# A change to a kernel

A Trainium2 kernel in raw Bass. Each change is traced through the code before it is run; then its result is given, and at the end why.

## The inputs

From the reference program:

~~~python
kernel_name = 'mk_conv_seq_d1_conv_nhwc768_1b4fcf'
_drawn_inputs = setup_inputs
def setup_inputs(seed: int = 0):
    np.random.seed(seed)
    _w = jnp.asarray
    def _rec_inputs():
        import jax
        import jax.numpy as jnp
        _gk = jax.random.key(seed)
        x = -4.65e-05 + 0.9999 * jax.random.normal(jax.random.fold_in(_gk, 1), (4, 128, 128, 768), jnp.float32)
        return x
    x = _rec_inputs()
    def _L0_conv_setup():
        import jax, jax.numpy as jnp
        import numpy as np
        HIDDEN = 768
        NUM_BLOCKS = 8
        BLOCK = HIDDEN // NUM_BLOCKS
        FACTOR = 1
        LAMBDA = 0.01
        SCALE = 0.02
        def _softshrink(v, lam):
            return jnp.sign(v) * jnp.maximum(jnp.abs(v) - lam, 0.0)
        key = jax.random.key(seed)
        k0, k1, k2, k3, k4 = jax.random.split(key, 5)
        B, H, W, C = (4, 128, 128, HIDDEN)
        x = jax.random.normal(k0, (B, H, W, C), dtype=jnp.float32)
        w1 = SCALE * jax.random.normal(k1, (2, NUM_BLOCKS, BLOCK, BLOCK * FACTOR), dtype=jnp.float32)
        b1 = SCALE * jax.random.normal(k2, (2, NUM_BLOCKS, BLOCK * FACTOR), dtype=jnp.float32)
        w2 = SCALE * jax.random.normal(k3, (2, NUM_BLOCKS, BLOCK * FACTOR, BLOCK), dtype=jnp.float32)
        b2 = SCALE * jax.random.normal(k4, (2, NUM_BLOCKS, BLOCK), dtype=jnp.float32)
        return {'x': x, 'w1': w1, 'b1': b1, 'w2': w2, 'b2': b2}
    _L0_conv_all = _L0_conv_setup()
    _L0_conv_in = {k: v for k, v in _L0_conv_all.items() if k in ('w1', 'b1', 'w2', 'b2', )}
    del _L0_conv_all
    return {
        "x": x,
        "L0_conv_w1": _L0_conv_in["w1"],
        "L0_conv_b1": _L0_conv_in["b1"],
        "L0_conv_w2": _L0_conv_in["w2"],
        "L0_conv_b2": _L0_conv_in["b2"],
    }
def setup_inputs(seed=0):
    import zlib
    import numpy as np
    out = dict(_drawn_inputs(seed))
    spreads = {}
    factors = {'L0_conv_b1': 8.0}
    for name, (base, spread) in spreads.items():
        noise = np.random.default_rng([zlib.crc32(name.encode()), seed]).standard_normal(out[name].shape)
        drawn = base * np.exp(spread * noise) if base else spread * noise
        out[name] = jnp.asarray(drawn.astype(out[name].dtype))
    for name, factor in factors.items():
        out[name] = (out[name] * factor).astype(out[name].dtype)
    return out
~~~

## The kernel

This version passes the check below. Parts that the changes do not touch are left out, as marked.

~~~python
from contextlib import ExitStack
import numpy as np
import concourse.bass as bass
from concourse import mybir
F32 = mybir.dt.float32
F32R = mybir.dt.float32r
ALU = mybir.AluOpType
ACT = mybir.ActivationFunctionType
IMAGES, SIZE, HIDDEN, BLOCKS = 4, 128, 768, 8
BLOCK = HIDDEN // BLOCKS
UNITS = IMAGES * BLOCKS
# ... lines 12 to 21 stand in the diff
THIRD = BLOCK // 3
SPREAD = SIZE // 4
A_ROWS = 4
NA = TILE_ROWS // A_ROWS
CHUNK = 4
NQ = BLOCK // CHUNK
# ... lines 28 to 30 left out
NF = NQ - LATE
F_SLOTS = [(0, HALF + 1), (HALF + 1, SIZE)]
PIECES = [(1, 11), (12, 23), (24, 35), (36, 47)]
NP = len(PIECES)
FOLD_ROWS = 6
NFOLD = 2 * NP
A_ORDER = [g for t in range(NP) for b in range(3) for g in ((t, b), (2 * NP - 1 - t, b))]
# ... lines 38 to 49 left out
def slot_rows():
    rows = [0] * SIZE
# ... lines 52 to 57 left out
def sum_rows(b):
    own = [image_row(j) for j in range(TILE_ROWS)]
    spread = [4 * i + 2 for i in range(SPREAD)]
    last = spread[SPREAD // 2:]
    if b == 0:
        last = last[-1:] + last[:-1]
    return spread[:SPREAD // 2] + own + last
A_ACT = [at for at in range(NA) if at % 2 == 0 or at == NA - 3]
A_DVE = [at for at in range(NA) if at not in A_ACT]
EARLY = 18
INNER = (48, 81)
SEGMENTS = [(0, 0, BLOCK, 0, 0), (0, BLOCK, SIZE, 1, 0), (1, 0, HALF, 1, SIZE - BLOCK), (1, HALF, SIZE, 0, 0),
            (2, 0, BLOCK - HALF, 0, HALF), (2, BLOCK - HALF, SIZE, 1, 0)]
W2_COLUMNS = [tile * 2 * BLOCK for tile, *_ in SEGMENTS]
# ... lines 72 to 77 left out
    even, odd = np.zeros((SIZE, SIZE)), np.zeros((SIZE, SIZE))
# ... lines 79 to 98 left out
def fourier_mlp(nc, x, w1, b1, w2, b2, dft, out):
    with ExitStack() as ctx:
        def sb(name, shape, dtype=F32):
            return ctx.enter_context(nc.sbuf_tensor(name, shape, dtype))
        def sem(name):
            return ctx.enter_context(nc.semaphore(name))
        xs = [sb(f"x{i}", [SIZE, TILE_ROWS, SIZE]) for i in range(2)]
        spectrum = sb("spectrum", [SIZE, SIZE * PITCH])
        U = spectrum[:, :].rearrange("p (s j) -> p s j", j=PITCH)
        whole = [sb(f"whole{i}", [SIZE, 2, SIZE, 2]) for i in range(2)]
        halved = [sb(f"halved{i}", [SIZE, SIZE, 2]) for i in range(2)]
        mixed = [sb(f"mixed{i}", [SIZE, 2, 2, 2 * BLOCK]) for i in range(2)]
        hidden = [sb(f"hidden{i}", [SIZE, 2, 2, SIZE]) for i in range(2)]
        middle = [sb(f"middle{i}", [SIZE, 2, SIZE]) for i in range(2)]
        excess = sb("excess", [SIZE, BLOCK, 8])
        real_kw = sb("real_kw", [SIZE, BLOCK, 6])
        sums_high, sums_low = (sb(f"sums_{x}", [SIZE, RING, SIZE, CHUNK], F32R) for x in ("high", "low"))
        doubled = sb("doubled", [SIZE, FOLD_ROWS, SIZE])
        mats = sb("mats", [SIZE, 7 * SIZE])
        iw_high, iw_low = (sb(f"iw_{x}", [SIZE, 2, SIZE], F32R) for x in ("high", "low"))
        w1_whole = [sb(f"w1_whole{i}", [SIZE, 2, BLOCK]) for i in range(2)]
        w1_halved = [sb(f"w1_halved{i}", [SIZE, 2, BLOCK]) for i in range(2)]
        w2t = [sb(f"w2t{i}", [SIZE, 6 * BLOCK]) for i in range(2)]
# ... lines 122 to 132 stand in the diff
            return psum[0:p, i, 0:n]
# ... lines 134 to 145 stand in the diff
        def bank_d(s):
            pair = psum[:, 4 + 2 * (s % 2):6 + 2 * (s % 2), :].rearrange("p y n -> p (y n)")
            return pair.rearrange("p (q n) -> p q n", q=8)[:, :, 0:BLOCK]
        def rows_d(s):
            return 8 if None not in GROUPS[s] else 6
        def parts_d(s):
            return bank_d(s).rearrange("p q c -> p c q")[:, :, 0:rows_d(s)]
        bank_flip = bank(0, SIZE, 2 * BLOCK).rearrange("p (k c) -> p k c", k=2)
        def bank_e(q):
            return bank(4 + q % E_BANKS).rearrange("p (c h) -> p h c", h=SIZE)
        def bank_f(q):
            return bank(F_BANKS[q % len(F_BANKS)] if q < NF else 2 + q - NF).rearrange("p (h c) -> p h c", c=CHUNK)
        def spread_sums(q):
            first = bank_f(q)[:, 0]
            return bass.AP(first.tensor, first.offset, [first.ap[0], [(SIZE - SPREAD // 2) * CHUNK, 2], [CHUNK, SPREAD // 2], [1, CHUNK]])
        def spread_part(t, q):
            b, c = divmod(q * CHUNK, THIRD)
            second = (MIDDLE, MIDDLE + 2, MIDDLE + 1)[b]
            first = t[:, b, BLOCK + c:BLOCK + c + CHUNK]
            return bass.AP(first.tensor, first.offset, [first.ap[0], [(second - b) * SIZE, 2], [3 * SIZE, SPREAD // 2], [1, CHUNK]])
        x_loaded = [[sem(f"x_loaded{i}_{p}") for p in range(NP)] for i in range(2)]
        half_set, x_halved = sem("half_set"), sem("x_halved")
# ... lines 168 to 174 stand in the diff
        padding_set = sem("padding_set")
        w_negated = sem("w_negated")
        middle_done = sem("middle_done")
        u_zeroed = sem("u_zeroed")
        early_gathered, first_halved = sem("early_gathered"), sem("first_halved")
        whole_gathered, halved_gathered = sem("whole_gathered"), sem("halved_gathered")
        a_done, act_copied, dve_copied = sem("a_done"), sem("act_copied"), sem("dve_copied")
# ... lines 182 to 188 stand in the diff
        pool_steps, dve_sums = sem("pool_steps"), sem("dve_sums")
        unfold_even, unfolded = sem("unfold_even"), sem("unfolded")
        block = ctx.enter_context(nc.Block())
        PAIRS = UNITS // 2
        UNROLL = 2
        PER_IMAGE = BLOCKS // 2
        def channels(m, par):
            return bass.ds((m % PER_IMAGE) * (2 * BLOCK) + par * BLOCK, BLOCK)
        def pixels(t, m, par):
            return t[m // PER_IMAGE].rearrange("h w c -> w h c")[:, :, channels(m, par)]
        def mirrored(t, lo, hi):
            return t[:, TILE_ROWS - hi:TILE_ROWS - lo + 1, :][:, ::-1, :]
        def transfers(t, view, p):
# ... lines 202 to 214 left out
            if p == 0:
                yield t[:, MIDDLE, 0:BLOCK], view[:, HALF]
                yield t[:, MIDDLE, BLOCK:], view[:, SIZE - 2, 0:THIRD]
        TRANSFERS = [14] + [12] * (NP - 1)
        def columns(s):
            return [k for k, kw in enumerate(GROUPS[s]) if kw is not None]
        def first_parts(lo, hi):
            j = 2 + 2 * GROUPS[0][0]
            return U[:, lo:hi, j:j + 8].rearrange("p s (y c r) -> p c y s r", y=2, c=2)
        def pairs(s):
            return 1 if GROUPS[s][1] is None else 2
        def evict_views(g):
            (t, b), (own, spread) = g, group_slots(*g)
            j = 2 if t < NP else 4
            third = U[b * THIRD:(b + 1) * THIRD, spread:spread + A_ROWS, j:j + SIZE]
# ... lines 230 to 258 stand in the diff
                    sp.dma_start(image, tile).then_inc(x_stored[par][p], 16)
            sp.dma_start(mats[:, :], dft[:, 0:7 * SIZE]).then_inc(mats_loaded, 16)
            sp.dma_start(excess[:, :, :].rearrange("p a b -> p (a b)")[:, 0:2 * SIZE],
# ... lines 262 to 271 stand in the diff
                        if p < NP:
                            store_piece(m, par, p)
                        if p > 0:
# ... lines 275 to 281 stand in the diff
            for par in range(2):
                for p in range(NP):
                    sp.wait_ge(x_stored[par][p], PAIRS * (16 * TRANSFERS[p]))
        @block.gpsimd
        def _(pool):
            def fold(m, par):
                t = xs[par]
                steps = (m * 2 + par - 1) * (2 * NFOLD)
                for i in range(NFOLD):
                    lo, hi = max(i * FOLD_ROWS, 1), i * FOLD_ROWS + (FOLD_ROWS - 1)
                    if i % 2 == 0:
                        pool.wait_ge(x_loaded[par][i // 2], (m + 1) * (16 * TRANSFERS[i // 2]))
                    up, down, twice = t[:, lo:hi + 1, :], mirrored(t, lo, hi), doubled[:, 0:hi + 1 - lo]
# ... lines 295 to 302 left out
                    pool.tensor_tensor(up, up, down, ALU.add).then_inc(pool_steps, 1)
                    pool.wait_ge(pool_steps, steps + 2 * (i + 1))
                    if i == 0:
                        pool.tensor_tensor(odd, t[:, 0, BLOCK:], twice_odd, ALU.subtract)
# ... lines 307 to 313 stand in the diff
            pool.wait_ge(half_set, 1)
            halve(0, 0)
            fold(0, 1)
            with pool.Fori(1, PAIRS) as m:
# ... lines 318 to 323 left out
        def _(act):
            def gather_whole(s):
                w, j = whole[s % 2], 2 + 2 * GROUPS[s][0]
                if s == REAL:
                    re, im = (U[:, :, j:j + 2].rearrange("p s k -> p k s") for j in (2, SIZE + 2))
                    act.activation(w[0:BLOCK, :, :, 0], re[0:BLOCK], ACT.Copy)
                    act.activation(w[BLOCK:SIZE, :, :, 0], im[HALF:BLOCK], ACT.Copy).then_inc(whole_gathered, 1)
                elif s == 0:
                    act.activation(w[0:BLOCK, :, slice(*INNER)], first_parts(*INNER)[0:BLOCK, 0], ACT.Copy).then_inc(whole_gathered, 1)
                elif GROUPS[s][3] is None:
# ... lines 334 to 336 left out
                    act.activation(w[BLOCK:SIZE, 1, :, 0], U[HALF:BLOCK, :, j + 5], ACT.Copy).then_inc(whole_gathered, 1)
                else:
                    parts = U[:, :, j:j + 8].rearrange("p s (y c r) -> p c y s r", y=2, c=2)
                    act.activation(w[0:BLOCK], parts[0:BLOCK, 0], ACT.Copy)
                    act.activation(w[BLOCK:SIZE], parts[HALF:BLOCK, 1], ACT.Copy).then_inc(whole_gathered, 1)
            def gather_halved(s):
                h, j = halved[s % 2], 2 + 2 * GROUPS[s][0]
                if s == REAL:
                    im = U[:, :, SIZE + 2:SIZE + 4].rearrange("p s k -> p k s")
                    act.activation(h[0:HALF, :, 0], im[0:HALF, 0], ACT.Copy)
                    act.activation(h[HALF:SIZE, :, 0], im[0:HALF, 1], ACT.Copy).then_inc(halved_gathered, 1)
                elif GROUPS[s][3] is None:
                    act.activation(h[0:HALF], U[0:HALF, :, j + 2:j + 4], ACT.Copy)
                    act.activation(h[HALF:SIZE, :, 0], U[0:HALF, :, j + 5], ACT.Copy).then_inc(halved_gathered, 1)
                else:
                    parts = U[:, :, j:j + 8].rearrange("p s (y c r) -> p c y s r", y=2, c=2)
                    act.activation(h[0:HALF], parts[0:HALF, 1, 0], ACT.Copy)
                    act.activation(h[HALF:SIZE], parts[0:HALF, 1, 1], ACT.Copy).then_inc(halved_gathered, 1)
            def hide(par, n, s):
                act.wait_ge(c_done, n * NS + (s + 1))
                tiles = hidden[s % 2]
                act.activation(tiles[:, 0, 0:pairs(s)], bank_c[:, 0, 0:pairs(s)], ACT.Relu,
                               bias=b1t[par][:, 0:1]).then_inc(relu_done, 1)
                k = pairs(s) if None not in GROUPS[s] else 1
                act.activation(tiles[:, 1, 0:k], bank_c[:, 1, 0:k], ACT.Relu,
                               bias=b1t[par][:, 2:3]).then_inc(relu_done, 1)
            def exceed(n, s):
                act.wait_ge(d_done, n * NS + (s + 1))
                if s >= 1:
                    act.wait_ge(shrunk, n * NS + s)
                act.activation(excess[:, :, 0:rows_d(s)], parts_d(s), ACT.Relu, bias=over[:, 0:1]).then_inc(excess_done, 1)
            def forward(n):
                for at in A_ACT:
                    act.wait_ge(a_done, n * NA + (at + 1))
                    src = bank_a(at).rearrange("p (s j) -> p s j", s=A_ROWS)
                    rows, third = evict_views(A_ORDER[at])
                    act.activation(rows, src[0:BLOCK], ACT.Copy)
                    act.activation(third, src[BLOCK:], ACT.Copy).then_inc(act_copied, 1)
            def negate(m, par, k):
                act.wait_ge(w_loaded[par], (m + 1) * W_LOADS * 16)
                parts = [w1_whole[par][BLOCK:SIZE, 0], w1_halved[par][:, 0]]
# ... lines 378 to 384 stand in the diff
                gather_whole(0)
                act.wait_ge(w_loaded[par], (m + 1) * W_LOADS * 16)
                gather_halved(1)
                gather_whole(1)
                for k in range(NS // 2 + 2):
                    odd, even = 2 * k + 1, 2 * k + 2
                    if k > 0 and odd < NS:
                        act.wait_ge(b_done, n * NS + (odd - 1))
                        gather_whole(odd)
                    if k > 0:
                        hide(par, n, even - 4)
                    if k > 1:
                        exceed(n, odd - 4)
                    if k > 0 and odd - 2 < NS:
# ... lines 399 to 406 stand in the diff
                    if k > 0:
                        exceed(n, even - 4)
                    if even < NS:
                        gather_halved(even)
# ... lines 411 to 451 stand in the diff
                    ends, odd = t[:, 0:MIDDLE + 1:MIDDLE, 0:BLOCK], t[:, MIDDLE, BLOCK:]
                    dve.tensor_tensor(ends, ends, ends, ALU.add)
                    dve.tensor_tensor(t[:, 0, BLOCK:], t[:, 0, BLOCK:], odd, ALU.add)
                dve.tensor_tensor(up, up, down, ALU.add).then_inc(dve_sums, 1)
# ... lines 456 to 459 left out
            dve.memset(U[0:BLOCK, HALF + 1:SIZE, 2:4], 0.0).then_inc(u_zeroed, 1)
            def unfold_step(n, par, k):
                x_unit, (lo, hi) = xs[par], PIECES[k // 2]
                up, down = x_unit[:, lo:hi + 1, :], mirrored(x_unit, lo, hi)
                if k == 0:
                    dve.wait_ge(f_added, n * NF + NF)
                    dve.wait_ge(f_late_added, n * LATE + LATE)
                even, odd = x_unit[:, 0, BLOCK:], x_unit[:, MIDDLE, BLOCK:]
                if k % 2 == 0:
                    if k == 0:
                        dve.tensor_tensor(even, even, odd, ALU.add)
                    dve.tensor_tensor(up, up, down, ALU.add).then_inc(unfold_even, 1)
                else:
                    dve.wait_ge(unfold_even, n * NP + (k // 2 + 1))
# ... lines 474 to 493 stand in the diff
                    if len(views) == 3:
                        dve.tensor_copy(views[0], src[0:BLOCK, 0:A_ROWS - 1])
                        dve.tensor_copy(views[1], src[0:BLOCK, A_ROWS - 1:])
                    else:
                        dve.tensor_copy(views[0], src[0:BLOCK])
                    dve.tensor_copy(views[-1], src[BLOCK:]).then_inc(dve_copied, 1)
                    if at in (EARLY - 1, EARLY + 1):
                        dve.wait_ge(act_copied, n * len(A_ACT) + EARLY // 2)
                        dve.wait_ge(dve_copied, n * len(A_DVE) + EARLY // 2)
                        lo, hi = (0, INNER[0]) if at < EARLY else (INNER[1], SIZE)
                        parts = first_parts(lo, hi)
                        dve.tensor_copy(whole[0][0:BLOCK, :, lo:hi], parts[0:BLOCK, 0])
# ... lines 506 to 511 stand in the diff
                dve.tensor_copy(whole[0][BLOCK:SIZE, :, slice(*INNER)], parts[HALF:BLOCK, 1]).then_inc(early_gathered, 1)
                dve.tensor_copy(halved[0][0:HALF, slice(*INNER)], parts[0:HALF, 1, 0])
# ... lines 514 to 520 stand in the diff
                                  ALU.add, ALU.max).then_inc(middle_done, 1)
            def shrink(n, s):
                rows, j = rows_d(s), 2 + 2 * GROUPS[s][0]
                dst = real_kw[:, :, :] if s == REAL else U[:, 0:BLOCK, j:j + rows]
                dve.wait_ge(excess_done, n * NS + (s + 1))
                dve.scalar_tensor_tensor(dst, parts_d(s), LAMBDA, excess[:, :, 0:rows], op0=ALU.add,
# ... lines 527 to 557 stand in the diff
                part = x_unit[:, :, q * CHUNK:(q + 1) * CHUNK]
                dve.scalar_tensor_tensor(part, part, 0.5, bank_f(q)[:, SPREAD // 2:SIZE - SPREAD // 2], op0=ALU.mult, op1=ALU.add)
                part = spread_part(x_unit, q)
                if q == 0:
                    dve.wait_ge(x_halved, n + 1)
                dve.tensor_tensor(part, part, spread_sums(q), ALU.add).then_inc(f_added if q < NF else f_late_added, 1)
            def inverse(par, n):
                for batch in range(0, NQ, BATCH):
                    for q in range(batch, batch + BATCH):
                        dve.wait_ge(high_copied, n * NQ + (q + 1))
                        dve.tensor_tensor(sums_low[:, q % RING], bank_e(q), sums_high[:, q % RING],
                                          ALU.subtract).then_inc(low_copied, 1)
                    for q in range(batch - BATCH, batch):
                        if q >= 0:
                            add(par, n, q)
            def forward_next(n, m, par):
                forward(n)
                for q in range(NF, NQ):
                    add(1 - par, n - 1, q)
            def body(loop, unit, last=False):
                m, par = loop * UNROLL + (unit + 1) // 2, (unit + 1) % 2
                n = m * 2 + par
# ... lines 580 to 588 stand in the diff
                    body(loop, unit)
            for unit in range(2 * UNROLL - 1):
                body(PAIRS // UNROLL - 1, unit, last=unit == 2 * UNROLL - 2)
            inverse(1, UNITS - 1)
            for q in range(NF, NQ):
                add(1, UNITS - 1, q)
            for k in range(2 * NP):
                unfold_step(UNITS - 1, 1, k)
        @block.tensor
        def _(pe):
            def mat(columns):
                return mats[:, columns]
            def stage_a(m, par, n, first, end, end_of=None):
                for at, g in list(enumerate(A_ORDER))[first:end]:
                    if at % (NA // NP) == 0:
                        pe.wait_ge(x_folded[par], m * NFOLD + 2 * (at // (NA // NP) + 1))
                    if at >= AHEAD + 4:
                        if at % 2 == 0:
# ... lines 607 to 619 stand in the diff
                    last.then_inc(a_done, 1)
            def wait_banks_b(n, s):
                if s == 0:
                    pe.wait_ge(f_added, n * NF)
                elif s >= 2:
                    pe.wait_ge(b_copied, n * NS + (s if s > 2 else 1))
            def stage_b_whole(par, n, s):
                if s == 0:
                    pe.wait_ge(w_negated, (n + 1) * W_SIGNS)
# ... lines 629 to 632 left out
                for k in columns(s):
                    last = pe.matmul(bank_b(s, k), whole[s % 2][:, k // 2, :, k % 2], w1_whole[par][:, :, :].rearrange("p r o -> p (r o)"),
                                     start=s % 2 == 0 and k % 2 == 0, stop=s % 2 == 1, skip_group_check=True)
                if s % 2 == 1:
                    last.then_inc(b_done, 1)
            def stage_b_halved(par, n, s):
                if s % 2 == 1:
                    wait_banks_b(n, s)
                if s == 0:
                    pe.wait_ge(first_halved, n + 1)
                else:
                    pe.wait_ge(halved_gathered, n * (NS - 1) + s)
                for i in range(2):
                    for y in range(2):
                        if i + 2 * y in columns(s):
                            rows = slice(y * HALF, (y + 1) * HALF)
                            last = pe.matmul(bank_b(s, i + 2 * y), halved[s % 2][rows, :, i],
                                             w1_halved[par][rows, :, :].rearrange("p r o -> p (r o)"),
                                             start=s % 2 == 1 and i == 0, stop=s % 2 == 0, skip_group_check=True)
                if s % 2 == 0:
                    last.then_inc(b_done, 1)
            def stage_c(n, s):
                pe.wait_ge(b_copied, n * NS + (s + 1))
# ... lines 656 to 660 left out
                for i in range(pairs(s)):
                    flat = mixed[s % 2][:, i].rearrange("p y o -> p (y o)")
                    out = [bank_c[:, 0, i], middle_c[:, i], bank_c[:, 1, i]]
                    for tile in range(3 if i + 2 in columns(s) else 2):
                        last = pe.matmul(out[tile], flat[:, tile * SIZE:(tile + 1) * SIZE], mat(FH), start=True, stop=True)
                last.then_inc(c_done, 1)
            def sums_d(s, k):
                return bank_d(s)[:, 2 * k:2 * k + 2]
# ... lines 669 to 682 stand in the diff
                    if k == 2:
                        pe.wait_ge(relu_done, n * (2 * NS) + (2 * s + 2))
                    last = pe.matmul(sums_d(s, k), hidden[s % 2][:, k // 2, k % 2], w2_tile(par, slice(0, SIZE), 2 * (k // 2)),
                                     start=False, stop=s % 2 == 1, skip_group_check=True)
                if s % 2 == 1:
                    last.then_inc(d_done, 1)
            def stage_d_middle(par, n, s):
                pe.wait_ge(middle_done, n * NS + (s + 1))
                for i in range(2):
                    for y in range(2):
                        if i + 2 * y in columns(s):
                            rows = slice(y * HALF, (y + 1) * HALF)
                            last = pe.matmul(sums_d(s, i + 2 * y), middle[s % 2][rows, i], w2_tile(par, rows, 1),
                                             start=False, stop=s % 2 == 0, skip_group_check=True)
                if s % 2 == 0:
                    last.then_inc(d_done, 1)
            def flip(n):
                pe.wait_ge(b_copied, n * NS + NS)
                pe.wait_ge(shrunk, n * NS + (REAL + 1))
                pe.matmul(bank_flip, mat(FLIP_RE), real_kw[:, :, 0::4].rearrange("p c k -> p k c"), start=True, stop=False)
                pe.matmul(bank_flip, mat(FLIP_IM), real_kw[:, :, 1::4].rearrange("p c k -> p k c"), start=False, stop=True).then_inc(flip_done, 1)
            def stage_e(n, q):
                if q == 0:
                    pe.wait_ge(shrunk, n * NS + NS)
                    pe.wait_ge(flip_copied, n + 1)
                if q >= E_BANKS:
                    pe.wait_ge(low_copied, n * NQ + (q - E_BANKS + 1))
                for i in range(CHUNK):
                    last = pe.matmul(bank_e(q)[:, :, i], U[:, q * CHUNK + i, 4:], mat(IH_FIRST if q * CHUNK < THIRD else IH), start=True, stop=True)
                last.then_inc(e_done, 1)
            def stage_f(n, q):
                pe.wait_ge(low_copied, n * NQ + (q + 1))
                if len(F_BANKS) <= q < NF:
                    pe.wait_ge(f_added, n * NF + (q - len(F_BANKS) + 1))
                for j, (lo, hi) in enumerate(F_SLOTS):
# ... lines 718 to 720 left out
                    last = pe.matmul(out, iw_low[:, j], high, start=False, stop=True)
                last.then_inc(f_done, 1)
            def layers(par, n):
                for k in range(NS // 2 + 2):
                    odd, even = 2 * k - 1, 2 * k
                    if 0 < odd < NS:
                        stage_b_whole(par, n, odd)
                    if k > 0:
                        stage_c(n, even - 2)
                    if k > 1:
                        stage_d_outer(par, n, odd - 2)
                    if 0 < odd < NS:
                        stage_c(n, odd)
                    if k > 0:
                        if even >= NS:
# ... lines 736 to 743 stand in the diff
                        stage_b_halved(par, n, even)
# ... lines 745 to 752 stand in the diff
            def inverse(n):
                for batch in range(0, NQ, BATCH):
                    for q in range(batch, batch + BATCH):
                        stage_e(n, q)
                    for q in range(batch - BATCH, batch):
                        if q >= 0:
                            stage_f(n, q)
            def late(n):
                for q in range(NF, NQ):
                    stage_f(n, q)
            def body(loop, unit):
                m, par = loop * UNROLL + unit // 2, unit % 2
                n = m * 2 + par
                layers(par, n)
                stage_a(m + par, 1 - par, n + 1, 0, AHEAD)
                inverse(n)
                stage_a(m + par, 1 - par, n + 1, AHEAD, NA, end_of=n)
# ... lines 770 to 776 stand in the diff
                    body(loop, unit)
            for unit in range(2 * UNROLL - 1):
                body(PAIRS // UNROLL - 1, unit)
            layers(1, UNITS - 1)
            inverse(UNITS - 1)
# ... lines 782 to 794 left out
~~~

## The check

Each version is built for the chip and then run in the instruction-level simulator with its race detector on. The run must end, and the outputs must be finite and agree with the reference within bounds. A version can fail by a data race, a semaphore race, a deadlock, NaN or inf, wrong values, a read of memory that it has not written, or a refusal by the build. The simulator fills memory that was never written with NaN and refuses most reads of bytes that still belong to an earlier tile.

## Change 1, to the kernel above

~~~diff
--- before.py
+++ after.py
@@ -12,10 +12,10 @@
 HALF = SIZE // 2
 LAMBDA = 0.01
 FW_EVEN, FW_ODD, FH, IH, IH_FIRST, FLIP_RE, FLIP_IM, IW_COS, IW_SIN = (slice(SIZE * i, SIZE * (i + 1)) for i in range(9))
-GROUPS = [(1, 2, 3, 4), (0, None, HALF, None)] + [tuple(range(k, k + 4)) for k in range(5, HALF - 3, 4)]
+GROUPS = [(1, 2, 3, 4), (5, 6, 7, 8), (0, None, HALF, None)] + [tuple(range(k, k + 4)) for k in range(9, HALF - 3, 4)]
 GROUPS += [(HALF - 3, HALF - 2, HALF - 1, None)]
 NS = len(GROUPS)
-REAL = 1
+REAL = 2
 PITCH = SIZE + 4
 TILE_ROWS = 3 * SIZE // 4
 MIDDLE = TILE_ROWS // 2
@@ -122,11 +122,6 @@
         over = sb("over", [SIZE, 1])
         half = sb("half", [SIZE, 1])
         b1t = [sb(f"b1t{i}", [SIZE, 3]) for i in range(2)]
-        LOW_ROW = 32
-        b2t = [sb(f"b2t{i}", [LOW_ROW + 1, 2 * BLOCK]) for i in range(2)]
-        b2_high = sb("b2_high", [LOW_ROW + 1, 2 * BLOCK], F32R)
-        b2_parts = sb("b2_parts", [SIZE, 2 * BLOCK], F32R)
-        picks = sb("picks", [SIZE, SIZE], F32R)
         b2_rows = [sb(f"b2_rows{i}", [SIZE, 2, BLOCK]) for i in range(2)]
         psum = ctx.enter_context(nc.psum_tensor("psum", [SIZE, 8, 512], F32))
         def bank(i, p=SIZE, n=512):
@@ -134,12 +129,17 @@
         E_BANKS, F_BANKS = 3, [0, 1, 7]
         AHEAD = 2
         def bank_a(at):
-            return bank(2 + at if at < AHEAD else 4 + (at + 1) % 4)
+            return bank(2 + at if at < AHEAD else (4, 7, 5, 6)[(at - AHEAD) % 4])
         def banks_b(s):
             return 6 if s == 1 else 0
         def bank_b(s, k):
+            if s == 1:
+                return bank_d(s)[:, 2 * k:2 * k + 2]
             return bank(banks_b(s) + k // 2)[:, (k % 2) * 2 * BLOCK:(k % 2 + 1) * 2 * BLOCK]
-        def both_b(s):
+        def both_b(s, i=None):
+            if s == 1:
+                return psum[:, banks_b(s):banks_b(s) + 2, 4 * i * SIZE // 2:4 * (i + 1) * SIZE // 2].rearrange(
+                    "p y (r n) -> p y r n", r=2)[:, :, :, 0:BLOCK]
             return psum[:, banks_b(s):banks_b(s) + 2, 0:4 * BLOCK].rearrange("p y (i o) -> p i y o", i=2)
         bank_c = bank(2).rearrange("p (y i h) -> p y i h", y=2, i=2)
         middle_c = bank(3, SIZE, 2 * SIZE).rearrange("p (i h) -> p i h", i=2)
@@ -168,7 +168,7 @@
         x_folded = [sem(f"x_folded{i}") for i in range(2)]
         x_stored = [[sem(f"x_stored{i}_{p}") for p in range(NP)] for i in range(2)]
         w_loaded = [sem(f"w_loaded{i}") for i in range(2)]
-        W_LOADS = 7 + 3 * len(SEGMENTS) + 3
+        W_LOADS = 7 + 3 * len(SEGMENTS) + 1
         W_SIGNS = 2 + len(NEGATED)
         mats_loaded, iw_loaded = sem("mats_loaded"), sem("iw_loaded")
         iw_split = sem("iw_split")
@@ -182,7 +182,7 @@
         b_done, b_copied = sem("b_done"), sem("b_copied")
         c_done, relu_done = sem("c_done"), sem("relu_done")
         d_done, excess_done, shrunk = sem("d_done"), sem("excess_done"), sem("shrunk")
-        b2_split, seeded = sem("b2_split"), sem("seeded")
+        seeded = sem("seeded")
         flip_done, flip_copied = sem("flip_done"), sem("flip_copied")
         e_done, high_copied, low_copied = sem("e_done"), sem("high_copied"), sem("low_copied")
         f_done, f_added, f_late_added = sem("f_done"), sem("f_added"), sem("f_late_added")
@@ -230,29 +230,27 @@
             if g == (2 * NP - 1, 0):
                 return U[0:BLOCK, own:own + A_ROWS - 1, j:j + SIZE], U[0:BLOCK, HALF:HALF + 1, 2:SIZE + 2], third
             return U[0:BLOCK, own:own + A_ROWS, j:j + SIZE], third
+        def load_w(engine, m, par):
+            blk = (m % PER_IMAGE) * 2 + par
+            def put(dst, src):
+                engine.dma_start(dst, src).then_inc(w_loaded[par], 16)
+            put(w1_whole[par][0:BLOCK], w1[:, blk].rearrange("r i o -> i r o"))
+            for t, lo, rows in ((w1_whole, BLOCK, slice(HALF, BLOCK)), (w1_halved, 0, slice(0, HALF)),
+                                (w1_halved, HALF, slice(0, HALF))):
+                for half in range(2):
+                    put(t[par][lo:lo + rows.stop - rows.start, half], w1[half ^ 1, blk, rows])
+            for (tile, lo, hi, r, c), col in zip(SEGMENTS, W2_COLUMNS):
+                rows = slice(c, c + hi - lo)
+                for half in range(2):
+                    put(w2t[par][lo:hi, col + half * BLOCK:col + (half + 1) * BLOCK], w2[half ^ r, blk, rows])
+                with nc.allow_non_contiguous_dma(reason="a bias on each partition"):
+                    put(b1t[par][lo:hi, tile:tile + 1], b1[r, blk, rows].unsqueeze(1))
+            put(b2_rows[par][:, :, :], b2[:, blk].partition_broadcast(SIZE))
         @block.sync
         def _(sp):
             def load_piece(m, par, p):
                 for tile, image in transfers(xs[par], pixels(x, m, par), p):
                     sp.dma_start(tile, image).then_inc(x_loaded[par][p], 16)
-            def load_w(m, par):
-                blk = (m % PER_IMAGE) * 2 + par
-                def put(dst, src):
-                    sp.dma_start(dst, src).then_inc(w_loaded[par], 16)
-                put(w1_whole[par][0:BLOCK], w1[:, blk].rearrange("r i o -> i r o"))
-                for t, lo, rows in ((w1_whole, BLOCK, slice(HALF, BLOCK)), (w1_halved, 0, slice(0, HALF)),
-                                    (w1_halved, HALF, slice(0, HALF))):
-                    for half in range(2):
-                        put(t[par][lo:lo + rows.stop - rows.start, half], w1[half ^ 1, blk, rows])
-                for (tile, lo, hi, r, c), col in zip(SEGMENTS, W2_COLUMNS):
-                    rows = slice(c, c + hi - lo)
-                    for half in range(2):
-                        put(w2t[par][lo:hi, col + half * BLOCK:col + (half + 1) * BLOCK], w2[half ^ r, blk, rows])
-                    with nc.allow_non_contiguous_dma(reason="a bias on each partition"):
-                        put(b1t[par][lo:hi, tile:tile + 1], b1[r, blk, rows].unsqueeze(1))
-                put(b2_rows[par][:, :, :], b2[:, blk].partition_broadcast(SIZE))
-                for row in (0, LOW_ROW):
-                    put(b2t[par][row:row + 1, :].rearrange("p (r c) -> p r c", r=2), b2[:, blk].unsqueeze(0))
             def store_piece(m, par, p):
                 sp.wait_ge(unfolded, (m * 2 + par) * NP + (p + 1))
                 for tile, image in transfers(xs[par], pixels(out, m, par), p):
@@ -262,10 +260,9 @@
                          dft[:, 7 * SIZE:]).then_inc(iw_loaded, 16)
             for p in range(NP):
                 load_piece(0, 0, p)
-            load_w(0, 0)
             for p in range(NP):
                 load_piece(0, 1, p)
-            load_w(0, 1)
+            load_w(sp, 0, 1)
             with sp.Fori(0, PAIRS - 1) as m:
                 for par in range(2):
                     for p in range(NP + 1):
@@ -275,7 +272,7 @@
                             sp.wait_ge(x_stored[par][p - 1], (m + 1) * (16 * TRANSFERS[p - 1]))
                             load_piece(m + 1, par, p - 1)
                         if p == 0:
-                            load_w(m + 1, par)
+                            load_w(sp, m + 1, par)
             for par in range(2):
                 for p in range(NP):
                     store_piece(PAIRS - 1, par, p)
@@ -307,7 +304,7 @@
                     pool.tensor_tensor(down, up, twice, ALU.subtract).then_inc(x_folded[par], 1)
             def halve(n, par):
                 part = xs[par][:, :, BLOCK:]
-                pool.wait_ge(a_done, n * NA + NA)
+                pool.wait_ge(first_halved, n + 1)
                 pool.tensor_tensor(part, part, half[:, :].unsqueeze(2).broadcast_to([SIZE, TILE_ROWS, THIRD]),
                                    ALU.mult).then_inc(x_halved, 1)
             pool.memset(half[:, :], 0.5).then_inc(half_set, 1)
@@ -378,7 +375,7 @@
                 parts += [w2t[par][lo:hi, col:col + BLOCK] for lo, hi, col in NEGATED]
                 for part in parts[2 * k:2 * k + 2]:
                     act.activation(part, part, ACT.Copy, scale=-1.0).then_inc(w_negated, 1)
-            def layers(m, par, n, last):
+            def layers(m, par, n):
                 act.wait_ge(u_zeroed, n + 2)
                 act.wait_ge(act_copied, (n + 1) * len(A_ACT))
                 act.wait_ge(dve_copied, (n + 1) * len(A_DVE))
@@ -399,8 +396,6 @@
                         hide(par, n, odd - 2)
                     if k > 0 and odd < NS:
                         gather_halved(odd)
-                    if 0 <= k - NS // 4 < W_SIGNS // 2 and not last:
-                        negate(m + par, 1 - par, k - NS // 4)
                     if even < NS:
                         act.wait_ge(b_done, n * NS + (even - 1))
                         gather_whole(even)
@@ -411,41 +406,39 @@
                 act.wait_ge(flip_done, n + 1)
                 act.activation(U[:, 0:BLOCK, SIZE + 2:].rearrange("p c k -> p k c"), bank_flip,
                                ACT.Copy).then_inc(flip_copied, 1)
-            def inverse(n):
+            def inverse(n, m=None, par=None):
                 for q in range(NQ):
+                    if m is not None and q in (12, 14, 16):
+                        negate(m, par, (q - 12) // 2)
                     act.wait_ge(e_done, n * NQ + (q + 1))
                     act.activation(sums_high[:, q % RING], bank_e(q), ACT.Copy).then_inc(high_copied, 1)
-            def body(loop, unit, last=False):
+            def body(loop, unit):
                 m, par = loop * UNROLL + (unit + 1) // 2, (unit + 1) % 2
                 n = m * 2 + par
-                inverse(n - 1)
+                inverse(n - 1, m, par)
                 forward(n)
-                layers(m, par, n, last)
+                layers(m, par, n)
+            load_w(act, 0, 0)
+            forward(0)
             for k in range(W_SIGNS // 2):
                 negate(0, 0, k)
-            forward(0)
-            layers(0, 0, 0, False)
+            layers(0, 0, 0)
             with act.Fori(0, PAIRS // UNROLL - 1) as loop:
                 for unit in range(2 * UNROLL):
                     body(loop, unit)
             for unit in range(2 * UNROLL - 1):
-                body(PAIRS // UNROLL - 1, unit, last=unit == 2 * UNROLL - 2)
+                body(PAIRS // UNROLL - 1, unit)
             inverse(UNITS - 1)
         @block.vector
         def _(dve):
             dve.memset(over[:, :], -LAMBDA).then_inc(padding_set, 1)
-            dve.memset(b2_parts[:, :].bitcast(F32), 0.0).then_inc(padding_set, 1)
-            dve.memset(picks[:, :].bitcast(F32), 0.0).then_inc(padding_set, 1)
-            dve.wait_ge(padding_set, 3)
-            for row in (0, LOW_ROW):
-                dve.memset(picks[row:row + 1, :].bitcast(F32), 1.0).then_inc(padding_set, 1)
             iw = excess[:, :, :].rearrange("p a b -> p (a b)")[:, 0:2 * SIZE].rearrange("p (a b) -> p a b", a=2)
             dve.wait_ge(iw_loaded, 16)
             dve.tensor_copy(iw_high[:, :, :], iw).then_inc(iw_split, 1)
             dve.wait_ge(iw_split, 1)
             dve.tensor_tensor(iw_low[:, :, :], iw, iw_high[:, :, :], ALU.subtract).then_inc(iw_split, 1)
-            t = xs[0]
-            for i, (lo, hi) in enumerate(PIECES):
+            def fold_first(i):
+                t, (lo, hi) = xs[0], PIECES[i]
                 up, down = t[:, lo:hi + 1, :], mirrored(t, lo, hi)
                 dve.wait_ge(x_loaded[0][i], 16 * TRANSFERS[i])
                 if i == 0:
@@ -474,20 +467,10 @@
                     if k == 1:
                         dve.scalar_tensor_tensor(odd, odd, -2.0, even, op0=ALU.mult, op1=ALU.add)
                     dve.scalar_tensor_tensor(down, down, -2.0, up, op0=ALU.mult, op1=ALU.add).then_inc(unfolded, 1)
-            def split_bias(m, par, k):
-                n = m * 2 + par
-                if k == 0:
-                    dve.wait_ge(w_loaded[par], (m + 1) * W_LOADS * 16)
-                    dve.tensor_copy(b2_parts[0:1, :], b2t[par][0:1, :]).then_inc(b2_split, 1)
-                elif k == 1:
-                    dve.tensor_copy(b2_high[LOW_ROW:, :], b2t[par][LOW_ROW:, :]).then_inc(b2_split, 1)
-                else:
-                    dve.wait_ge(b2_split, n * 3 + 2)
-                    dve.tensor_tensor(b2_parts[LOW_ROW:LOW_ROW + 1, :], b2t[par][LOW_ROW:, :], b2_high[LOW_ROW:, :],
-                                      ALU.subtract).then_inc(b2_split, 1)
-            def forward(n):
-                dve.memset(U[0:BLOCK, 0:HALF + 1, SIZE + 2:SIZE + 4], 0.0).then_inc(u_zeroed, 1)
-                for at in A_DVE:
+            def forward(n, first=0, end=NA):
+                if first == 0:
+                    dve.memset(U[0:BLOCK, 0:HALF + 1, SIZE + 2:SIZE + 4], 0.0).then_inc(u_zeroed, 1)
+                for at in [at for at in A_DVE if first <= at < end]:
                     dve.wait_ge(a_done, n * NA + (at + 1))
                     src = bank_a(at).rearrange("p (s j) -> p s j", s=A_ROWS)
                     views = evict_views(A_ORDER[at])
@@ -506,6 +489,8 @@
                         dve.tensor_copy(whole[0][BLOCK:SIZE, :, lo:hi], parts[HALF:BLOCK, 1]).then_inc(early_gathered, 1)
                         for y in range(2):
                             dve.tensor_copy(halved[0][y * HALF:(y + 1) * HALF, lo:hi], parts[0:HALF, 1, y])
+                if end < NA:
+                    return
                 dve.wait_ge(act_copied, (n + 1) * len(A_ACT))
                 dve.wait_ge(dve_copied, (n + 1) * len(A_DVE))
                 parts = first_parts(*INNER)
@@ -514,7 +499,13 @@
                 dve.tensor_copy(halved[0][HALF:SIZE, slice(*INNER)], parts[0:HALF, 1, 1]).then_inc(first_halved, 1)
             def mix(n, s):
                 dve.wait_ge(b_done, n * NS + (s + 1))
-                dve.tensor_copy(mixed[s % 2][:, 0:pairs(s)], both_b(s)[:, 0:pairs(s)]).then_inc(b_copied, 1)
+                if s == 1:
+                    for i in range(2):
+                        flat = mixed[s % 2][:, i].rearrange("p y (r o) -> p y r o", r=2)
+                        copied = dve.tensor_copy(flat, both_b(s, i))
+                else:
+                    copied = dve.tensor_copy(mixed[s % 2][:, 0:pairs(s)], both_b(s)[:, 0:pairs(s)])
+                copied.then_inc(b_copied, 1)
             def hide_middle(par, n, s):
                 dve.wait_ge(c_done, n * NS + (s + 1))
                 dve.tensor_scalar(middle[s % 2][:, 0:pairs(s)], middle_c[:, 0:pairs(s)], b1t[par][:, 1:2], 0.0,
@@ -527,31 +518,33 @@
                                          op1=ALU.min).then_inc(shrunk, 1)
             def seed(par, n, s):
                 k = rows_d(s) // 2
-                dve.wait_ge(shrunk, n * NS + (s - 1))
+                if s == 1:
+                    dve.wait_ge(b_copied, n * NS + 2)
+                elif s >= 2:
+                    dve.wait_ge(shrunk, n * NS + (s - 1))
                 dve.tensor_copy(bank_d(s).rearrange("p (k r) c -> p k r c", r=2)[:, 0:k],
                                 b2_rows[par][:, :, :].unsqueeze(1).broadcast_to([SIZE, k, 2, BLOCK])).then_inc(seeded, 1)
             def layers(m, par, n, first, last):
                 mix(n, 0)
+                seed(par, n, 0)
                 for k in range(1, NS // 2 + 2):
                     odd, even = 2 * k - 1, 2 * k
                     if odd < NS:
                         mix(n, odd)
                     hide_middle(par, n, even - 2)
-                    if k <= 2 * NP and not first:
-                        unfold_step(n - 1, 1 - par, k - 1)
+                    if 2 <= k <= 2 * NP + 1 and not first:
+                        unfold_step(n - 1, 1 - par, k - 2)
                     if k > 1:
                         shrink(n, odd - 2)
                     if odd < NS:
                         hide_middle(par, n, odd)
-                    if 1 < k and odd < NS:
+                    if odd < NS:
                         seed(par, n, odd)
                     if even < NS:
                         mix(n, even)
                     shrink(n, even - 2)
                     if even < NS:
                         seed(par, n, even)
-                    if 0 <= k - NS // 4 < 3 and not last:
-                        split_bias(m + par, 1 - par, k - NS // 4)
             def add(par, n, q):
                 x_unit = xs[par]
                 dve.wait_ge(f_done, n * NQ + (q + 1))
@@ -580,9 +573,14 @@
                 inverse(1 - par, n - 1)
                 forward_next(n, m, par)
                 layers(m, par, n, False, last)
-            for k in range(3):
-                split_bias(0, 0, k)
-            forward(0)
+            fold_first(0)
+            forward(0, 0, 4)
+            fold_first(1)
+            forward(0, 4, 10)
+            fold_first(2)
+            forward(0, 10, 18)
+            fold_first(3)
+            forward(0, 18)
             layers(0, 0, 0, True, False)
             with dve.Fori(0, PAIRS // UNROLL - 1) as loop:
                 for unit in range(2 * UNROLL):
@@ -607,13 +605,13 @@
                             pe.wait_ge(act_copied, n * len(A_ACT) + (at // 2 - 1))
                         else:
                             pe.wait_ge(dve_copied, n * len(A_DVE) + (at // 2 - 1))
-                    elif end_of is not None and at == AHEAD:
+                    elif end_of is not None and at == AHEAD + 1:
                         pe.wait_ge(f_added, end_of * NF + (NF - 1))
-                    elif end_of is not None and at > AHEAD + 1:
-                        pe.wait_ge(low_copied, end_of * NQ + (NQ + at - AHEAD - 3))
+                    elif end_of is not None and at >= AHEAD:
+                        pe.wait_ge(low_copied, end_of * NQ + (NQ - 2 if at == AHEAD else NQ + at - AHEAD - 3))
                     for i, j in enumerate(group_rows(*g)):
                         last = pe.matmul(bank_a(at)[:, i * SIZE:(i + 1) * SIZE], xs[par][:, j, :],
-                                         mat(FW_EVEN if g[0] < NP else FW_ODD), start=True, stop=True)
+                                         mat(FW_EVEN if g[0] < NP else FW_ODD), start=i == 0, stop=True, skip_group_check=True)
                         if j == MIDDLE:
                             last = pe.matmul(bank_a(at)[0:BLOCK, i * SIZE:(i + 1) * SIZE], xs[par][:, j, 0:BLOCK],
                                              mat(FW_EVEN), start=True, stop=True)
@@ -669,14 +667,7 @@
             def w2_tile(par, rows, tile):
                 return w2t[par][rows, tile * 2 * BLOCK:(tile + 1) * 2 * BLOCK].rearrange("p (r c) -> p r c", r=2)
             def start_d(n, s):
-                if s >= 2:
-                    pe.wait_ge(seeded, n * (NS - 2) + (s - 1))
-                    return
-                pe.wait_ge(b2_split, n * 3 + 3)
-                bias = b2_parts[:, :].rearrange("p (r c) -> p r c", r=2).unsqueeze(1).broadcast_to([SIZE, 2, 2, BLOCK])
-                for y in range(2):
-                    pe.matmul(bank_d(s)[:, 4 * y:4 * y + 4].rearrange("p (k r) c -> p k r c", r=2), picks[:, :], bias,
-                              start=True, stop=False, skip_group_check=True)
+                pe.wait_ge(seeded, n * NS + (s + 1))
             def stage_d_outer(par, n, s):
                 pe.wait_ge(relu_done, n * (2 * NS) + (2 * s + 1))
                 for k in columns(s):
@@ -736,8 +727,6 @@
                             flip(n)
                         start_d(n, even - 2)
                         stage_d_outer(par, n, even - 2)
-                    if odd == 1:
-                        start_d(n, odd)
                     if even < NS:
                         stage_b_whole(par, n, even)
                     if even < NS:
@@ -745,8 +734,7 @@
                     if k > 0:
                         stage_d_middle(par, n, even - 2)
                     if 0 < odd < NS:
-                        if odd > 1:
-                            start_d(n, odd)
+                        start_d(n, odd)
                         stage_d_middle(par, n, odd)
                     if odd + 2 < NS:
                         stage_b_halved(par, n, odd + 2)
@@ -770,7 +758,7 @@
                 late(n)
             pe.wait_ge(iw_split, 2)
             pe.wait_ge(mats_loaded, 16)
-            pe.wait_ge(padding_set, 5)
+            pe.wait_ge(padding_set, 1)
             stage_a(0, 0, 0, 0, NA)
             with pe.Fori(0, PAIRS // UNROLL - 1) as loop:
                 for unit in range(2 * UNROLL):
~~~

### Trace

1. Hunks in order.
- `GROUPS`/`REAL`: (5,6,7,8) becomes s=1, the real group becomes s=2.
- The `b2t`, `b2_high`, `b2_parts`, `picks` buffers go.
- `bank_a` cycles (4,7,5,6). `bank_b(1,k)` and `both_b(1,i)` use the `bank_d` layout in banks 6 and 7.
- `W_LOADS` loses 2, and semaphore `b2_split` goes.
- `load_w` takes an engine, and ACT issues the load for (0,0).
- `halve` waits on `first_halved`.
- `negate` moves into ACT `inverse`, and ACT runs `forward(0)` earlier.
- DVE interleaves `fold_first` with a split `forward`. `mix(1)` becomes two copies. `seed` now covers s=0 and 1. `unfold_step` is shifted by one k.
- PE: `stage_a` waits and start flags, `start_d`, and the `padding_set` count.

2. Group count and parity. 1 + 1 + 1 + 13 (9..57) + 1 = 17 = `NS`, as before. From s=3 on nothing moves. `REAL` is now even: `stage_b_whole` starts k=0 in bank 0 and k=2 in bank 1, and `stage_b_halved` then adds i=0 for both y and increments `b_done`. `wait_banks_b` for s=2 wants `b_copied` 1, which is s=0, the former user of banks 0 and 1. ACT waits for `b_done` n*17+1 before it refills `whole[0]`. `REAL` reads U columns 2, 3, 130 and 131. `shrink(0)` writes columns 4..11 and `shrink(1)` writes 12..19, so neither destroys its input.

3. Does `bank_a` collide with stages E and F? at=2→4, 3→7, 4→5, 5→6, and at reuses the bank of at-4. The last E uses are q=21→4, 22→5, 23→6. At=2 waits `low_copied` NQ-2=22, at=4 waits 23, at=5 waits 24: each is exactly right. At=3 waits `f_added` NF-1. PE `inverse` issues F only up to NQ-BATCH and `late` issues NF onward. `late` writes banks 2+q-NF with no wait on evictions, so the unseen LATE appears to be 2, giving NF=22; the last bank-7 F is q=20, which needs 21=NF-1. For at=22, `act_copied` 10 covers at=18; for at=23, `dve_copied` 10 covers at=19.

4. D for s=0 and s=1 no longer has a starting matmul. Are the written-bits set under the seeds? The Trainium skill's PSUM page says VectorE writes leave the bits alone, that `first_mm` clears the whole bank, and that a matmul without it adds only where the bit is set. The last A users are at=22 in bank 4 and at=20 in bank 5. With `start=i == 0` the first of four 128-column matmuls clears the bank and the others overwrite and set bits, so all 512 columns end set. The old flag would have left only the last 128.

5. The extra `MIDDLE` matmul still has `start=True`. `evict_views` treats g=(7,0) specially, and row 48 comes with piece 0, so the row lies in a t=7 group: at=1, 3 or 5, in banks 3, 7 or 6. It is never the last user of banks 4 or 5. `start=True` clears bits, not data, and any later columns there would find clear bits and overwrite, so the values hold.

6. Bank bits for s=1: `stage_b_halved` starts k=0 in bank 6 and k=2 in bank 7, then writes k=1 and k=3 without start. Each k covers q=2k and 2k+1, 96 columns each, on 128 partitions. These are the exact columns of `sums_d(1,k)`. So after the seed, D adds. Later odd s inherit the bits, and later even s inherit A's bits in banks 4 and 5.

7. `both_b(1,i)` slices 256i..256(i+1) of banks 6 and 7, split as r=2 by 128, first 96. `bank_b(1,k)` lies at bank 6+k//2, column 256(k%2)+128r. It matches `mixed[:, i]` as y, r, o. The first copy carries no increment, but the second does on the same queue, which the skill calls strict FIFO.

8. Is the matmul for s=1 legal? Its output is [128,2,96] and its moving operand is flat [128,192]: 192 elements each, within one bank. Other calls give both operands the same rank. Whether the builder compares rank is not shown; the hardware counts match. This stays as a residual doubt.

9. Seed ordering. `seed(0)` follows `mix(0)`, and DVE has already waited for all `act_copied` and `dve_copied`, so banks 4 and 5 are evicted. `seed(1)` waits `b_copied` n*17+2, after both copies. `seed(2)` waits `shrunk` 1. `b2_rows` lost the DVE wait of `split_bias`; the chain is now `w_loaded` → `negate` → `w_negated` → PE stage B → `b_done` → `mix(0)` → seed. The PE waits `seeded` n*17+s+1, one increment per s, 17 per unit.

10. Deadlock in layers, k=1. DVE: mix 1, hide_middle 0 and 1, seed 1, mix 2, shrink 0, seed 2. PE: B whole 1, C 0, C 1, `start_d(0)` met by `seed(0)`, D outer 0, B 2, D middle 0, `start_d(1)` met. C 1 needs `b_copied` 2 from mix 1. No cycle. At k=2, D outer 1 follows `seed(1)`, shrink 1 follows it, then seed 3. For the last k=9, shrink 16 needs exceed 16, which needs D 16 and shrink 15, and DVE issues shrink 15 just before.

11. Prologue. A at 0..5 needs `fold_first(0)`; DVE then handles 1 and 3. At 7 needs `dve_copied` 2, met. Folds 1, 2 and 3 precede DVE's first waits on at 7, 13 and 19. At=17 wants both copied counters at 9: ACT has 0..16 even, DVE 1..17 odd. `u_zeroed` and `first_halved` still rise once per unit. ACT's `forward(0)` needs no weights.

12. Weights. The loads are 7+18+1=26=`W_LOADS`. `negate` for unit n runs in `inverse(n-1)`; its load is issued once `unfolded` shows piece 0 of unit n-2, during DVE layers(n-1), so there is no cycle. Refill m=1 on SP starts after that unit's weights were waited for and used. `NEGATED` is left out; the three calls fit `W_SIGNS`=6, consistent with the pairwise slicing and three r=1 segments with one split.

13. `unfold_step` k-2 for k=2..9 gives 0..7, all eight steps. `halve` waits for `first_halved`, which follows every `a_done`; DVE's `x_halved` wait comes later, in `inverse`. `padding_set` 1 covers `over`. No printed line still uses a removed buffer.

14. Weighing. The riskiest new access is the D accumulation onto seeds in banks 4 to 7 with `start=False`. It is closed by `start=i == 0` for banks 4 and 5, and by the `bank_d` layout of `bank_b` for 6 and 7. What is left is the rank mismatch of step 8 and the unseen `NEGATED`. The forecast is a pass.

Verdict before the run: it passes the check (chance of passing: 79 in 100).

### Result

The version passed the check.

## Why change 1 passed

A near version deadlocked:

~~~text
DeadlockException: Deadlock detected!
simulate(): machine quiescent with 30 timeline(s) still parked — deadlock:
  core 0 I-1510: parked on SemWait { wait: SyncWait { sync_type: semaphore, id: 130, ant_name: Some("first_halved"), wait_mode: sem_ge_imm, wait_value: Some(1), wait_reg: None }, receive_overhead_ns: 35 }
  core 0 I-16603: parked on SemWait { wait: SyncWait { sync_type: semaphore, id: 155, ant_name: Some("unfolded"), wait_mode: sem_ge_reg, wait_value: None, wait_reg: Some("SP_tmp_189") }, receive_overhead_ns: 0 }
[cut]
~~~

From that version to this one:

~~~diff
--- before.py
+++ after.py
@@ -577,9 +577,9 @@
             forward(0, 0, 4)
             fold_first(1)
-            forward(0, 4, 12)
+            forward(0, 4, 10)
             fold_first(2)
-            forward(0, 12, 20)
+            forward(0, 10, 18)
             fold_first(3)
-            forward(0, 20)
+            forward(0, 18)
             layers(0, 0, 0, True, False)
             with dve.Fori(0, PAIRS // UNROLL - 1) as loop:
~~~

The most fragile place is the DVE prologue, where `fold_first` and slices of `forward` alternate. With NA = 24 and NP = 4, PE waits on `x_folded` at at = 0, 6, 12 and 18, for 2, 4, 6 and 8. Each slice may therefore wait only for groups whose fold DVE has already issued.

In this version `forward(0, 10, 18)` handles at = 11, 13, 15, 17. Its largest wait is `a_done` 18, which is groups 0 to 17, and these need only folds 0 to 2. `fold_first(3)` then frees at = 18, and `forward(0, 18)` handles 19 and 23.

The near version ran `forward(0, 12, 20)` before `fold_first(3)`. At at = 19 DVE waits for `a_done` 20. PE is held at at = 18 on `x_folded` 8, which `fold_first(3)` supplies only later on the same DVE queue. `first_halved` is incremented at the end of `forward`, so it stays at 0. I-1510, parked on `first_halved` at 1, is likely Pool's `halve(0, 0)`, and the parked `unfolded` wait is downstream. The printed part of the message does not show the DVE and PE waits. The cycle follows from the code, as does the deciding rule: an in-order queue must not wait for work that needs its own later instruction.

The trace in hindsight. The forecast was right. Step 11 decided it: "Folds 1, 2 and 3 precede DVE's first waits on at 7, 13 and 19". Recounted, this holds: the slices handle 1, 3; 5, 7, 9; 11, 13, 15, 17; then 19, 23. Both copied counters at 9 for at = 17 also hold. Step 3 guessed LATE = 2, step 5 inferred the group that holds row 48, and step 12 took `W_SIGNS` as 6 from an unprinted `NEGATED`. Step 8 left open the rank of the operands; the pass settles that the build takes them, while their behaviour on a chip was not run. Step 11 did not spell out how close the slice limits are: moving the last limit from 18 to 20 closes the cycle.

To carry over. When a producer and the evictions that depend on it are interleaved on one in-order queue, take the largest semaphore value that each slice waits for, and check that the other engine can reach it with only the producer steps already issued.
